# A change to a kernel

A Trainium2 kernel in raw Bass. Each change is traced through the code before it is run; then its result is given, and at the end why.

## The inputs

The reference program's inputs, by name, type and shape:

~~~text
L0_attn_x: float32 [2, 1024, 256]
L0_attn_norm_w: float32 [256]
L0_attn_norm_b: float32 [256]
L0_attn_x_proj_w: float32 [256, 256]
L0_attn_dt_proj_w: float32 [256, 128]
L0_attn_dt_proj_b: float32 [256]
L0_attn_A_log: float32 [256, 64]
L0_attn_D_param: float32 [256]
L0_attn_out_proj_w: float32 [256, 256]
L0_ffn_gate_w: float32 [64, 256]
L0_ffn_gate_bias: float32 [64]
L0_ffn_w_up_shared: float32 [256, 512]
L0_ffn_w_down_shared: float32 [512, 256]
L0_ffn_w1_experts: float32 [64, 256, 128]
L0_ffn_w2_experts: float32 [64, 128, 256]
~~~

## The kernel

This version passes the check below. Parts that the changes do not touch are left out, as marked.

~~~python
import numpy as np
import concourse.bass as bass
from concourse import mybir
from contextlib import ExitStack
P = 128
T = 2048
NBATCH = 2
L = T // NBATCH
D = 256
N = 64
RANK = 128
PERIOD = 64
EXPERTS, TOPK, GROUPS, TOPG = 64, 6, 8, 4
INTER, SHARED = 128, 512
SCALE = 2.5
EPS = 1e-5
BIG = 1e30
TT = T // P
BLK = 8
CH = D // BLK
PAIRS = CH // 2
SL = NBATCH * PAIRS
GRP = 8
PRE = 1
NPRE = PRE * SL
LATE = (BLK - 1) * SL + 8
COMB = 9
MPI = 15
MBUF = 3
NPAIR = MPI * (BLK - 1 - PRE)
NMT = 2 * NPAIR
NXT = NMT + 4
DLEAD, GLEAD, ULEAD = 2, 4, 3
SUB = 4
NPK = 4
NGS = 6
GSLEAD = 8
YSTEP = (0, 3, 6, 8, 10, 12, 14, 16, 16)
assert LATE == (BLK - 1) * SL + GSLEAD and NMT >= (T * TOPK + EXPERTS * (P - 1)) // P
PARTS = 3
ROWS = PARTS * 2 * SUB
RING = 12
def state_space_and_experts(nc, x, xprojT, dtT, vecs, A_l, outT, gateT, gbias, w_up, w_down, w_exp, out):
    f32, bf16 = mybir.dt.float32, mybir.dt.bfloat16
    i32, u32 = mybir.dt.int32, mybir.dt.uint32
    ALU, ACT, AX = mybir.AluOpType, mybir.ActivationFunctionType, mybir.AxisListType
    ctx = ExitStack()
    with ctx:
        def sb(name, shape, dt=f32):
            return ctx.enter_context(nc.sbuf_tensor(name, shape, dt))
        def sem(name):
            return ctx.enter_context(nc.semaphore(name))
        parts_d = nc.dram_tensor("parts_d", (2, PARTS, D, T), bf16, kind="Internal").ap()
        xg_d = nc.dram_tensor("xg_d", (NXT * P, D), f32, kind="Internal").ap()
        xs_d = nc.dram_tensor("xs_d", (T, D), f32, kind="Internal").ap()
        yg_d = nc.dram_tensor("yg_d", (NMT * P, D), f32, kind="Internal").ap()
        g_d = nc.dram_tensor("g_d", (D, NBATCH, L), f32, kind="Internal").ap()
        ys_d = nc.dram_tensor("ys_d", (D, NBATCH, L), f32, kind="Internal").ap()
        map_d = nc.dram_tensor("map_d", (2 * P, 1), u32, kind="Internal").ap()
        X = sb("X", [P, TT, D])
        XN = sb("XN", [P, TT, D])
# ... lines 62 to 65 left out
        emap = sb("emap", [1, 2 * P], u32)
# ... lines 67 to 69 left out
        B2 = sb("B2", [P, T])
        CB = sb("CB", [P, NBATCH, PERIOD, 32])
        H = sb("H", [P, 2 * GRP, L])
        U = sb("U", [P, 4, L])
        GS = sb("GS", [P, 2, L])
        PK = sb("PK", [P, NPK, 512], bf16)
        sel = sb("sel", [P, SUB, P], bf16)
        YS = sb("YS", [P, 2, P])
        XG = sb("XG", [P, MBUF, 2, D])
        WE = sb("WE", [P, MBUF, 2, 2 * INTER + D])
        W1 = WE[:, :, :, 0:2 * INTER].rearrange("p a u (k i) -> p a u k i", k=2)
        W2 = WE[:, :, :, 2 * INTER:]
        XT = sb("XT", [P, 2, 2, P])
        RL = sb("RL", [P, 2, P])
        AS = sb("AS", [P, 2, P])
        YO = sb("YO", [P, MBUF, 2, D])
        ps = ctx.enter_context(nc.psum_tensor("ps", [P, 8, 512], f32))
# ... lines 87 to 97 left out
        prt = H[:, 15, :].bitcast(bf16).rearrange("p (a t) -> p a t", a=2)
        XN2 = H[:, 8:12, :].rearrange("p a (b c) -> p (a b) c", c=D)
        prt3 = GS[:, :, :].rearrange("p a t -> p (a t)").bitcast(bf16).rearrange("p (a t) -> p a t", a=4)
        gslot = [X[:, 4 * n:4 * n + 4, :].rearrange("p a d -> p (a d)") for n in range(4)] + [GS[:, 0, :], GS[:, 1, :]]
        wup = WE[:, 0, :, :]
        wdn = WE[:, 1, :, :].rearrange("p u (k m) -> p (u k) m", k=2)
        hid = [WE[:, 2, 0, :], WE[:, 2, 1, :], XG[:, 0, :, :].rearrange("p u d -> p (u d)"),
# ... lines 105 to 111 left out
        OH = [H[:, 8 + k // 2, k % 2 * 512:(k % 2 + 1) * 512].bitcast(bf16) for k in range(TOPK)]
# ... lines 113 to 137 left out
        zeros_stored = sem("zeros_stored")
# ... lines 139 to 170 left out
        dt_bcast = sem("dt_bcast")
        g_bcast = sem("g_bcast")
        a_ready = sem("a_ready")
        g_used = sem("g_used")
        u_pool = sem("u_pool")
# ... lines 176 to 194 left out
        s_pk = [sem(f"parts_loaded{n}") for n in range(NPK)]
        s_gs = [sem(f"g_rows_loaded{n}") for n in range(NGS)]
        g_stored = sem("g_stored")
        sel_ready = sem("sel_ready")
        s_ys = [sem(f"y_stored{b}") for b in range(2)]
        s_mx = [sem(f"moe_loaded{b}") for b in range(MBUF)]
        s_mo = [sem(f"moe_stored{b}") for b in range(MBUF)]
# ... lines 202 to 204 left out
        def row(n):
            return WE[:, n % RING // 4, n % 4 // 2, n % 2 * D:(n % 2 + 1) * D]
        def at_least_0(value):
            return max(value, 0) if isinstance(value, int) else value
        def vector_tile(i):
            return i < NPRE or i >= LATE or i % 4 == 3
        def on_gpsimd(it, c):
            return not vector_tile(it * SL + c) if isinstance(it, int) else c % 4 != 3
        def by_gpsimd(it, c):
            if isinstance(it, int):
                return sum(not vector_tile(i) for i in range(it * SL + c))
            return (it - PRE) * (SL // 4 * 3) + c // 4 * 3 + min(c % 4, 3)
        def by_vector(it, c):
            if isinstance(it, int):
                return sum(vector_tile(i) for i in range(it * SL + c))
            return NPRE + (it - PRE) * (SL // 4) + c // 4
        def gs_slot(it, c):
            return by_gpsimd(it if isinstance(it, int) else PRE, c) % NGS
        def two_g(it, c):
            return isinstance(it, int) and (it * SL + c < NPRE or it * SL + c >= LATE)
        def half_g(it, c):
            return not two_g(it, c) and not on_gpsimd(it, c)
        def a_tile(c):
            return ps[:, 2 * (c % 2):2 * (c % 2) + 2, :].rearrange("p a c -> p (a c)")
        def beyond(it, c):
            return isinstance(it, int) and it * SL + c >= BLK * SL
        block = ctx.enter_context(nc.Block())
        JOBS = ([("xnT", q, "act") for q in range(8)] + [("logit", q, "act") for q in range(2)]
# ... lines 233 to 235 left out
        JN = {(k, q): n for n, (k, q, _) in enumerate(JOBS)}
        def job_bank(n):
            return n % 8 if n < 32 else 2 + (n - 32) % 6
        assert JN["dpre", 3] == 25 and JN["dt", 0] == 32
        SH_CUT = (14, 28, 2 * TT)
        STORED = [0, 6, 12, 18]
        def evac_no(n):
            return sum(1 for _, _, c in JOBS[:n + 1] if c == JOBS[n][2])
        @block.sync
        def _(sp):
# ... lines 246 to 258 left out
            for c in range(0, NXT, 8):
                n = min(8, NXT - c)
                sp.dma_start(zr[:, c:c + n, :], CB[:, :, :, :].rearrange("p b r m -> p (b r m)")[:, 0:n * D].rearrange("p (a d) -> p a d", d=D))\
                    .then_inc(zeros_stored, 16)
            sp.wait_ge(map_ready, 1)
            for c in range(2):
                sp.dma_start(map_d[c * P:(c + 1) * P, :],
                             mapv[:, c:c + 1]).then_inc(map_stored, 16)
            sp.wait_ge(map_stored, 32)
            sp.dma_start(emap[:, :], map_d.rearrange("a b -> b a")).then_inc(map_loaded, 16)
            sp.wait_ge(map_loaded, 16)
            def load_rates(block_no, b):
                sp.dma_start(Acur[:, b, :], Aneg[:, bass.ds(block_no * PAIRS, PAIRS)]).then_inc(s_acur[b], 16)
            def load_sub(block_no, q):
                b, ch = q // (PAIRS // SUB), q % (PAIRS // SUB) * 2 * SUB
                for g in range(4):
                    t0 = b * L + 512 * (g % 2)
                    sp.dma_start(PK[32 * g:32 * g + ROWS, q % NPK, :],
                                 parts_d[g // 2, :, bass.ds(block_no * CH + ch, 2 * SUB), t0:t0 + 512])\
                        .then_inc(s_pk[q % NPK], 16)
            def load_g(block_no, c, slot_no):
                b, pair = c // PAIRS % NBATCH, c % PAIRS
                for d2 in (1, 0):
                    sp.dma_start(gslot[slot_no][d2 * N:(d2 + 1) * N, :],
                                 g_d[bass.ds(block_no * CH + 2 * pair + d2, 1), b, :].broadcast_to((N, L)))\
                        .then_inc(s_gs[slot_no], 16)
            for q in range(4):
                h, b = q // 2, q % 2
                if q == 3:
# ... lines 288 to 295 left out
                for kind in range(2):
                    sp.wait_ge(split_ready, 2 * q + kind + 1)
                    for a in range(PARTS):
                        src = (prt[:, kind, :] if a == 2 else prt3[:, 2 * kind + a, :])
                        sp.dma_start(parts_d[kind, a, h * P:(h + 1) * P, b * L:(b + 1) * L], src)\
                            .then_inc(parts_stored, 16)
                    if kind == 1:
                        sp.dma_start(g_d[h * P:(h + 1) * P, b, :], dtg[:, 1, :]).then_inc(g_stored, 16)
            sp.wait_ge(parts_stored, 16 * 24)
            sp.wait_ge(g_stored, 16 * 4)
            sp.wait_ge(xs_stored, 16)
            def load_expert(m, par):
                sp.dma_start(XG[:, par, :, :],
                             xg_d[bass.ds(m * 2 * P, 2 * P), :].rearrange("(u p) d -> p u d", p=P))\
                    .then_inc(s_mx[par], 16)
                for u in range(2):
                    e = sp.value_load(emap[0:1, bass.ds(m * 2 + u, 1)], min_val=0, max_val=EXPERTS - 1)
                    sp.dma_start(WE[:, par, u, :],
                                 w_exp[bass.ds(e, 1)].rearrange("e p n -> (e p) n")).then_inc(s_mx[par], 16)
            def store_group(F, blk, s):
                par = s // GRP % 2
                sp.wait_ge(y_evac, F + 1)
                b, half = (s // PAIRS), (s // GRP) % 2
                for d2 in range(2):
                    dst = ys_d.rearrange("(k w g q) b (r c) -> k w b q r g c", k=BLK, w=2, q=2, r=PERIOD)
                    dst = dst[bass.ds(blk, 1), half, b, d2].rearrange("k r g c -> (k r) g c")
                    src = YS[d2:P - 1 + d2:2, par, :].rearrange("r (g c) -> r g c", g=GRP)
                    sp.dma_start(dst, src).then_inc(s_ys[par], 16)
            def body(it, moe):
                for s in range(SL):
                    if s % PAIRS == 0:
                        if not beyond(it, s + PAIRS):
                            sp.wait_ge(scan_done, it * SL + s)
                            load_rates(it + s // PAIRS, 1 - s // PAIRS)
                    if s % SUB == 0:
                        q = s // SUB + NPK - 1
                        if not beyond(it, q * SUB):
                            sp.wait_ge(dt_bcast, at_least_0(it * SL + (q - NPK + 1) * SUB))
                            load_sub(it + q // (SL // SUB), q % (SL // SUB))
                    c = s + GSLEAD
                    if not beyond(it, c) and on_gpsimd(it, c):
                        n = by_gpsimd(it, c)
                        sp.wait_ge(xs_stored, 16)
                        if not isinstance(n, int) or n >= NGS:
                            sp.wait_ge(u_pool, n - (NGS - 3))
                        load_g(it + c // SL, c % SL, gs_slot(it, c))
                    if s % GRP == GRP - 1:
                        F = it * 4 + s // GRP - 1
                        if not (isinstance(F, int) and F < 0):
                            ps_, pblk = ((s - GRP), it) if s >= GRP else (s - GRP + SL, it - 1)
                            store_group(F, pblk, ps_)
                    if moe:
                        j = (s - 1) // 2
                        if s % 2 == 1 and j < MPI:
                            m = (it - PRE) * MPI + j
                            sp.wait_ge(moe_L2, m + 1)
                            load_expert(m + 2, (j + 2) % MBUF)
                        j = s // 2 - 2 if s % 2 == 0 else MPI - 1 if s == SL - 1 else -1
                        if j >= 0:
                            m = (it - PRE) * MPI + j
                            sp.wait_ge(moe_out, m + 3)
                            sp.dma_start(yg_d[bass.ds(m * 2 * P, 2 * P), :].rearrange("(u p) d -> p u d", p=P),
                                         YO[:, j % MBUF, :, :]).then_inc(s_mo[j % MBUF], 16)
            for it in range(PRE):
                body(it, False)
            sp.wait_ge(scattered, 16 * TT * TOPK)
            for m in range(MBUF - 1):
                load_expert(m, m)
            with sp.Fori(PRE, BLK - 1) as it:
                body(it, True)
            sp.dma_start(XN[:, :, :], xs_d.rearrange("(k p) d -> p k d", p=P)).then_inc(x_again, 16)
            sp.wait_ge(u_pool, by_gpsimd(BLK, 0) + 2)
            sp.dma_start(wo, outT).then_inc(wend_in, 16)
            body(BLK - 1, False)
            sp.wait_ge(y_filled, BLK * 4 - 1)
            for par in range(2):
                sp.wait_ge(s_ys[par], 32 * ((BLK * 4 - par) // 2))
            sp.dma_start(H[:, 4:6, :], ys_d[0:P, :, :]).then_inc(s_yT, 16)
            store_group(BLK * 4 - 1, BLK - 1, SL - GRP)
            for par in range(2):
                sp.wait_ge(s_ys[par], 32 * (BLK * 4 // 2))
            sp.wait_ge(s_yT, 16)
            sp.dma_start(H[:, 6:8, :], ys_d[P:2 * P, :, :]).then_inc(s_yT, 16)
# ... lines 379 to 381 left out
            for par in range(2):
                sp.wait_ge(s_os[par], 16 * TT // 2)
            for par in range(MBUF):
                sp.wait_ge(s_mo[par], 16 * (NPAIR // MBUF + 1))
                sp.wait_ge(s_mx[par], 48 * len(range(par, NPAIR + MBUF - 1, MBUF)))
        @block.gpsimd
        def _(pool):
            nc.gpsimd.memset(CB[:, :, :, :], 0.0).then_inc(zero_set, 1)
            nc.gpsimd.memset(ident[:, :], 0.0).then_inc(pchain, 1)
            nc.gpsimd.memset(sel[:, :, :], 0.0).then_inc(pchain, 1)
            pool.wait_ge(pchain, 1)
            nc.gpsimd.affine_select(out=ident[:, :], in_=ident[:, :], compare_op=ALU.not_equal, fill=1.0,
                                    base=0, pattern=[[-1, P]], channel_multiplier=1).then_inc(consts, 1)
            nc.gpsimd.memset(tri, 1.0).then_inc(pchain, 1)
            nc.gpsimd.memset(ltri, 1.0).then_inc(pchain, 1)
            nc.gpsimd.memset(onesb, 1.0).then_inc(consts, 1)
            nc.gpsimd.memset(U[:, 0, 0:1], 0.0).then_inc(u_pool, 2)
            nc.gpsimd.memset(U[:, 0, 1:2], 0.0).then_inc(moe_L2, 1)
            nc.gpsimd.memset(U[:, 0, 2:3], 0.0).then_inc(moe_out, 2)
            for par in range(MBUF):
                nc.gpsimd.memset(U[:, 0, 3 + par:4 + par], 0.0).then_inc(s_mo[par], 16)
            nc.gpsimd.iota(iota_e, pattern=[[1, EXPERTS]], base=0, channel_multiplier=0,
                           allow_small_or_imprecise_dtypes=True).then_inc(consts, 1)
# ... lines 405 to 411 left out
            nc.gpsimd.affine_select(out=ltri, in_=ltri, compare_op=ALU.is_gt, fill=0.0, base=0,
                                    pattern=[[1, P]], channel_multiplier=-1).then_inc(consts, 1)
            pool.wait_ge(consts, 6)
            for a in range(PARTS):
                for g in range(4):
                    pool.wait_ge(sel_ready, 4 * a + g)
                    v = sel[32 * g:32 * g + 32, :, :].rearrange("p j (h n) -> p j h n", h=2)
                    nc.gpsimd.affine_select(out=v, in_=v, compare_op=ALU.not_equal, fill=1.0, base=-2 * SUB * a,
                                            pattern=[[-2, SUB], [-1, 2], [0, N]], channel_multiplier=1)\
                        .then_inc(sel_ready, 1)
            pool.wait_ge(sel_ready, 4 * PARTS)
            def scatter(k, t):
                pool.indirect_dma_start(xg_d, bass.IndirectOffsetOnAxis(ap=slot[:, k, t:t + 1].bitcast(u32), axis=0),
                                        XN[:, t, :], None).then_inc(scattered, 16)
            def body(it):
                for s in range(SL):
                    c = s + GLEAD
                    if not beyond(it, c) and on_gpsimd(it, c):
                        pool.wait_ge(s_gs[gs_slot(it, c)], (by_gpsimd(it, c) - gs_slot(it, c)) * 32 // NGS + 32)
                        pool.wait_ge(scan_done, it * SL + c - 3)
                        b = c // PAIRS % NBATCH
                        nc.gpsimd.tensor_tensor(U[:, c % 4, :], gslot[gs_slot(it, c)], B2[:, b * L:(b + 1) * L],
                                                ALU.mult).then_inc(u_pool, 1)
            def add_shared(first, last):
                for t in range(first, last):
                    pool.wait_ge(sh_copied, t + 1)
                    nc.gpsimd.tensor_tensor(X[:, t, :], shared_out[t % 2], X[:, t, :], ALU.add).then_inc(sh_ready, 1)
            add_shared(0, TT - 4)
            pool.wait_ge(slots_ready, 1)
            pool.wait_ge(zeros_stored, 16 * ((NXT + 7) // 8))
            for k in range(TOPK):
                for t in range(TT):
                    scatter(k, t)
# ... lines 445 to 450 left out
            body(BLK - 1)
            for par in range(MBUF):
                pool.wait_ge(s_mo[par], 16 * (NPAIR // MBUF + 1))
            pool.wait_ge(s_mx[(NPAIR + 1) % MBUF], 48 * ((NPAIR + 1) // MBUF + 1))
            pool.wait_ge(s_mx[NPAIR % MBUF], 48 * (NPAIR // MBUF + 1))
            for t in range(TT):
                for k in range(TOPK):
                    n = t * TOPK + k
                    pool.wait_ge(comb, at_least_0(n - RING + 1))
                    pool.indirect_dma_start(row(n), None, yg_d,
                                            bass.IndirectOffsetOnAxis(ap=slot[:, k, t:t + 1].bitcast(u32), axis=0))\
                        .then_inc(s_g[n % RING], 16)
        @block.scalar
        def _(act):
            for ln in range(2):
                act.wait_ge(stats_ready, ln + 1)
                nc.scalar.activation(rstd[:, :], rtmp[:, 0, :], ACT.Sqrt).then_inc(sqrt_ready, 1)
            for q in range(8):
                act.wait_ge(job_done, JN["xnT", q] + 1)
                h, g4 = q % 2, q // 2
                nc.scalar.copy(xnT[:, h, 512 * g4:512 * g4 + 512], ps[:, job_bank(JN["xnT", q]), :])\
                    .then_inc(act_evac, 1)
            for q in range(2):
                n = JN["logit", q]
                act.wait_ge(job_done, n + 1)
                nc.scalar.activation(U[:, 2, q * 512:(q + 1) * 512], ps[:, job_bank(n), :], ACT.Exp, scale=-1.0)\
                    .then_inc(act_evac, 1)
# ... lines 478 to 512 left out
            def decay(it, c):
                b, pair = c // PAIRS % NBATCH, c % PAIRS
                if pair == 0:
                    act.wait_ge(s_acur[b], (it + c // SL + 1) * 16)
                act.wait_ge(dt_bcast, it * SL + c + 1)
                nc.scalar.activation(a_tile(c), a_tile(c), ACT.Exp, scale=Acur[:, b, pair:pair + 1]).then_inc(a_ready, 1)
            def evac_group(F, par):
                if isinstance(F, int) and F < 0:
                    return
                act.wait_ge(y_filled, F + 1)
                act.wait_ge(s_ys[par], at_least_0((F - par) * 16))
                nc.scalar.copy(YS[:, par, :], ps[:, 7, 0:P]).then_inc(y_evac, 1)
            def body(it, moe):
                for s in range(SL):
                    if not beyond(it, s + DLEAD):
                        decay(it, s + DLEAD)
                    j = s // 2
                    m = (it - PRE) * MPI + j
                    if moe and s % 2 == 0 and 1 <= j <= MPI:
                        act.wait_ge(moe_L1, m)
                        nc.scalar.activation(RL[:, :, :], ps[:, 4, 0:2 * P].rearrange("p (u t) -> p u t", u=2), ACT.Relu)\
                            .then_inc(moe_relu, 1)
                        act.wait_ge(moe_relu, m)
                        act.wait_ge(moe_L2, m)
                        nc.scalar.activation(AS[:, :, :], RL[:, :, :], ACT.Square).then_inc(moe_sq, 1)
                    if moe and s % 2 == 0 and j < MPI:
                        act.wait_ge(moe_T, m + 1)
                        nc.scalar.copy(XT[:, :, :, :].rearrange("p u k t -> p (u k t)"), ps[:, 6, :]).then_inc(moe_xT, 1)
                    if moe and s % 2 == 1 and 1 <= j <= MPI:
                        act.wait_ge(moe_L2, m + 1)
                        act.wait_ge(s_mo[(j - 1) % MBUF], (it - PRE) * (16 * MPI // MBUF) + (j - 1) // MBUF * 16 + 16)
                        nc.scalar.copy(YO[:, (j - 1) % MBUF, :, :].rearrange("p u d -> p (u d)"), ps[:, 6, :])\
                            .then_inc(moe_out, 1)
                    if s % GRP == GRP - 1:
                        evac_group(it * 4 + s // GRP - 1, (s // GRP - 1) % 2)
            for c in range(DLEAD):
                decay(0, c)
# ... lines 550 to 556 left out
        def _(dve):
            count = [0]
            def link(ins):
                count[0] += 1
                ins.then_inc(chain, 1)
                dve.wait_ge(chain, count[0])
            V = nc.vector
            def layernorm(src, dst, ln):
                for k in range(TT):
                    if ln == 0 and k == 0:
# ... lines 567 to 646 left out
                dve.wait_ge(oh_ready, k + 1)
                link(V.tensor_tensor(ra, OH[k], sc, ALU.mult))
                link(V.tensor_reduce(wn[:, :, k], t64(ra), AX.X, ALU.add))
            dve.wait_ge(zeros_stored, 16 * ((NXT + 7) // 8))
            for b in range(2):
                n = JN["C", b]
                dve.wait_ge(job_done, n + 1)
# ... lines 654 to 663 left out
            for q in range(4):
                n = JN["prefix", q]
                dve.wait_ge(job_done, n + 1)
                dst = pos if q < 2 else tot
                V.tensor_copy(dst[:, 512 * (q % 2):512 * (q % 2) + 512], ps[:, job_bank(n), :]).then_inc(dve_evac, 1)
            dve.wait_ge(dve_evac, evac_no(JN["prefix", 3]))
            run = t64(rb)
# ... lines 671 to 725 left out
            dve.wait_ge(split_ready, 8)
            dve.wait_ge(slots_ready, 1)
            def product(it, c, k):
                b, v = c // PAIRS % NBATCH, by_vector(it, c)
                if two_g(it, c):
                    dve.wait_ge(g_bcast, 2 * v + 2)
                    V.tensor_tensor(U[:, c % 4, :].rearrange("p (a c) -> p a c", a=2), ps[:, 4:6, :],
                                    B2[:, b * L:(b + 1) * L].rearrange("p (a c) -> p a c", a=2), ALU.mult)\
                        .then_inc(g_used, 2)
                else:
                    dve.wait_ge(g_bcast, 2 * v + k + 1)
                    V.tensor_tensor(U[:, c % 4, 512 * k:512 * k + 512], ps[:, 5, :],
                                    B2[:, b * L + 512 * k:b * L + 512 * k + 512], ALU.mult).then_inc(g_used, 1)
            def scan(it, s):
                i = it * SL + s
                if isinstance(it, int) and i == GRP:
                    dve.wait_ge(parts_stored, 16 * 24)
                    dve.wait_ge(g_stored, 16 * 4)
                if s % GRP == 0:
                    dve.wait_ge(y_filled, at_least_0(it * 4 + s // GRP - 1))
                if on_gpsimd(it, s):
                    dve.wait_ge(u_pool, by_gpsimd(it, s) + 3)
                else:
                    dve.wait_ge(g_used, 2 * by_vector(it, s) + 2)
                dve.wait_ge(a_ready, i + 1)
                V.tensor_tensor_scan(H[:, (s // GRP % 2) * GRP + s % GRP, :],
                                     a_tile(s), U[:, s % 4, :], 0.0, ALU.mult, ALU.add).then_inc(scan_done, 1)
            def body(it, moe):
                for s in range(SL):
                    scan(it, s)
                    if not beyond(it, s + ULEAD - 1) and half_g(it, s + ULEAD - 1):
                        product(it, s + ULEAD - 1, 1)
                    if not beyond(it, s + ULEAD) and not on_gpsimd(it, s + ULEAD):
                        product(it, s + ULEAD, 0)
                    if isinstance(it, int) and it == BLK - 1 and s >= COMB:
                        for n in range(TT * TOPK * (s - COMB) // (SL - COMB), TT * TOPK * (s - COMB + 1) // (SL - COMB)):
                            combine(n)
            def combine(n):
                t, k = n // TOPK, n % TOPK
                dve.wait_ge(s_g[n % RING], 16 * (n // RING + 1))
                if n:
                    dve.wait_ge(comb, n)
                else:
                    dve.wait_ge(x_again, 16)
                V.scalar_tensor_tensor(XN[:, t, :], row(n), wn[:, t, k:k + 1], XN[:, t, :], ALU.mult, ALU.add)\
                    .then_inc(comb, 1)
# ... lines 772 to 795 left out
        def _(pe):
# ... lines 797 to 876 left out
            def y_rows(F, s, first, last):
                b = s // PAIRS
                hb = H[:, (s // GRP % 2) * GRP:(s // GRP % 2) * GRP + GRP, :]\
                    .rearrange("p g (c r) -> p g c r", r=PERIOD)
                if first == 0:
                    pe.wait_ge(scan_done, (F + 1) * GRP)
                    pe.wait_ge(y_evac, F)
                for i in range(first, last):
                    for j in range(4):
                        o = ps[32 * j:32 * j + 32, 7, 0:P].rearrange("p (g c) -> p g c", g=GRP)
                        ins = mm(o, CB[:, b, 16 * j + i, :], hb[:, :, :, 16 * j + i], start=(i == 0), stop=(i == 15))
                if last == 16:
                    ins.then_inc(y_filled, 1)
            def parts_for(it, c):
                q = c // SUB
                pe.wait_ge(s_pk[q % NPK], (it * (SL // SUB // NPK) + q // NPK + 1) * 64)
            def spread(g, c, bank):
                return mm(ps[:, bank, :], sel[32 * g:32 * g + ROWS, c % SUB, :],
                          PK[32 * g:32 * g + ROWS, c // SUB % NPK, :], start=True, stop=True)
            def bcast_dt(it, c):
                parts_for(it, c)
                pe.wait_ge(scan_done, at_least_0(it * SL + c - 1))
                spread(0, c, 2 * (c % 2))
                spread(1, c, 2 * (c % 2) + 1).then_inc(dt_bcast, 1)
            def bcast_g(it, c, k):
                v = by_vector(it, c)
                parts_for(it, c)
                if isinstance(it, int) and it * SL + c == LATE:
                    pe.wait_ge(moe_relu, NPAIR)
                if two_g(it, c):
                    pe.wait_ge(g_used, 2 * v)
                    spread(2, c, 4)
                    spread(3, c, 5).then_inc(g_bcast, 2)
                else:
                    pe.wait_ge(g_used, 2 * v + k)
                    spread(2 + k, c, 5).then_inc(g_bcast, 1)
            def body(it, moe):
                for s in range(SL):
                    j = s // 2
                    m = (it - PRE) * MPI + j
                    par = j % MBUF
                    if not beyond(it, s + DLEAD):
                        bcast_dt(it, s + DLEAD)
                    if moe and s % 2 == 0 and 1 <= j <= MPI:
                        pe.wait_ge(moe_xT, m)
                        for u in range(2):
                            for k in range(2):
                                ins = mm(ps[:, 4, u * P:(u + 1) * P], W1[:, (j - 1) % MBUF, u, k, :], XT[:, u, k, :],
                                         start=(k == 0), stop=(k == 1))
                        ins.then_inc(moe_L1, 1)
                    if moe and s % 2 == 1 and 1 <= j <= MPI:
                        pe.wait_ge(moe_sq, m)
                        pe.wait_ge(moe_xT, m + (j < MPI))
                        for u in range(2):
                            ins = mm(ps[:, 6, u * D:(u + 1) * D], AS[:, u, :], W2[:, (j - 1) % MBUF, u, :],
                                     start=True, stop=True)
                        ins.then_inc(moe_L2, 1)
                    F = it * 4 + s // GRP - 1
                    if not (isinstance(F, int) and F < 0) and s % GRP < GRP - 1:
                        y_rows(F, (s // GRP * GRP - GRP) % SL, YSTEP[s % GRP], YSTEP[s % GRP + 1])
                    if moe and s % 2 == 0 and j < MPI:
                        pe.wait_ge(s_mx[par], (m - par) * 16 + 48)
                        pe.wait_ge(moe_out, m + 1 + (j == 0))
                        for n in range(4):
                            ins = nc.tensor.transpose(ps[:, 6, n * P:(n + 1) * P],
                                                      XG[:, par, n // 2, n % 2 * P:(n % 2 + 1) * P], ident[:, :])
                        ins.then_inc(moe_T, 1)
                    if not beyond(it, s + GLEAD - 1) and half_g(it, s + GLEAD - 1):
                        bcast_g(it, s + GLEAD - 1, 1)
                    if not beyond(it, s + GLEAD) and not on_gpsimd(it, s + GLEAD):
                        bcast_g(it, s + GLEAD, 0)
            pe.wait_ge(sel_ready, 12)
            bcast_g(0, 0, 0)
            for c in range(DLEAD):
                bcast_dt(0, c)
# ... lines 952 to 956 left out
                body(it, True)
            body(BLK - 1, False)
            y_rows(BLK * 4 - 1, SL - GRP, 0, 16)
            pe.wait_ge(g_used, 2 * by_vector(BLK, 0))
            pe.wait_ge(wend_in, 16)
            pe.wait_ge(z2_ready, 4)
            for t in range(TT):
                pe.wait_ge(out_ready, at_least_0(t - 3))
                b = t // 8
                for h in range(2):
# ... lines 967 to 969 left out
def kernel(**inputs):
# ... lines 971 to 974 left out
    wp = np.concatenate([wp[:RANK], wp[RANK:RANK + N], wp[RANK:RANK + N], wp[RANK + N:], wp[RANK + N:]])
    def rows(m):
        return m.reshape(2, P, -1).transpose(1, 0, 2)
    arrays = {
# ... lines 979 to 993 left out
    args = [nc.dram_tensor(k, v.shape, mybir.dt.from_np(v.dtype), kind="ExternalInput").ap() for k, v in arrays.items()]
    args.append(nc.dram_tensor("out_dram", (T, D), mybir.dt.float32, kind="ExternalOutput").ap())
# ... lines 996 to 999 left out
~~~

## The check

Each version is built for the chip and then run in the instruction-level simulator with its race detector on. The run must end, and the outputs must be finite and agree with the reference within bounds. A version can fail by a data race, a semaphore race, a deadlock, NaN or inf, wrong values, a read of memory that it has not written, or a refusal by the build. The simulator fills memory that was never written with NaN and refuses most reads of bytes that still belong to an earlier tile.

## Change 1, to the kernel above

~~~diff
--- before.py
+++ after.py
@@ -23,7 +23,7 @@
 GRP = 8
 PRE = 1
 NPRE = PRE * SL
-LATE = (BLK - 1) * SL + 8
+LATE = (BLK - 1) * SL + 7
 COMB = 9
 MPI = 15
 MBUF = 3
@@ -33,10 +33,10 @@
 DLEAD, GLEAD, ULEAD = 2, 4, 3
 SUB = 4
 NPK = 4
-NGS = 6
+NGS = 4
 GSLEAD = 8
 YSTEP = (0, 3, 6, 8, 10, 12, 14, 16, 16)
-assert LATE == (BLK - 1) * SL + GSLEAD and NMT >= (T * TOPK + EXPERTS * (P - 1)) // P
+assert LATE == (BLK - 1) * SL + GSLEAD - 1 and NMT >= (T * TOPK + EXPERTS * (P - 1)) // P
 PARTS = 3
 ROWS = PARTS * 2 * SUB
 RING = 12
@@ -50,7 +50,7 @@
             return ctx.enter_context(nc.sbuf_tensor(name, shape, dt))
         def sem(name):
             return ctx.enter_context(nc.semaphore(name))
-        parts_d = nc.dram_tensor("parts_d", (2, PARTS, D, T), bf16, kind="Internal").ap()
+        pk_d = nc.dram_tensor("pk_d", (NBATCH * D // (2 * SUB), P, 512), bf16, kind="Internal").ap()
         xg_d = nc.dram_tensor("xg_d", (NXT * P, D), f32, kind="Internal").ap()
         xs_d = nc.dram_tensor("xs_d", (T, D), f32, kind="Internal").ap()
         yg_d = nc.dram_tensor("yg_d", (NMT * P, D), f32, kind="Internal").ap()
@@ -98,7 +98,7 @@
         prt = H[:, 15, :].bitcast(bf16).rearrange("p (a t) -> p a t", a=2)
         XN2 = H[:, 8:12, :].rearrange("p a (b c) -> p (a b) c", c=D)
         prt3 = GS[:, :, :].rearrange("p a t -> p (a t)").bitcast(bf16).rearrange("p (a t) -> p a t", a=4)
-        gslot = [X[:, 4 * n:4 * n + 4, :].rearrange("p a d -> p (a d)") for n in range(4)] + [GS[:, 0, :], GS[:, 1, :]]
+        gslot = [X[:, 4 * n:4 * n + 4, :].rearrange("p a d -> p (a d)") for n in range(NGS)]
         wup = WE[:, 0, :, :]
         wdn = WE[:, 1, :, :].rearrange("p u (k m) -> p (u k) m", k=2)
         hid = [WE[:, 2, 0, :], WE[:, 2, 1, :], XG[:, 0, :, :].rearrange("p u d -> p (u d)"),
@@ -195,6 +195,8 @@
         s_pk = [sem(f"parts_loaded{n}") for n in range(NPK)]
         s_gs = [sem(f"g_rows_loaded{n}") for n in range(NGS)]
         g_stored = sem("g_stored")
+        g_copied = sem("g_copied")
+        s_we = [sem(f"experts_loaded{b}") for b in range(MBUF)]
         sel_ready = sem("sel_ready")
         s_ys = [sem(f"y_stored{b}") for b in range(2)]
         s_mx = [sem(f"moe_loaded{b}") for b in range(MBUF)]
@@ -218,14 +220,60 @@
             if isinstance(it, int):
                 return sum(vector_tile(i) for i in range(it * SL + c))
             return NPRE + (it - PRE) * (SL // 4) + c // 4
-        def gs_slot(it, c):
-            return by_gpsimd(it if isinstance(it, int) else PRE, c) % NGS
+        def by_dma(it, c):
+            if isinstance(it, int):
+                return sum(not vector_tile(i) and i % 2 == 0 for i in range(it * SL + c))
+            return (it - PRE) * (SL // 2) + (c + 1) // 2
+        def by_act(it, c):
+            if isinstance(it, int):
+                return sum(not vector_tile(i) and i % 4 == 1 for i in range(it * SL + c))
+            return (it - PRE) * (SL // 4) + (c + 2) // 4
+        def dma_slot(c):
+            return c // 2 % NGS
+        def act_slot(c):
+            return c // 4 % 2
+        def g_rows_dma(it, c):
+            return on_gpsimd(it, c) and c % 2 == 0
+        def g_copy_act(it, c):
+            return on_gpsimd(it, c) and c % 4 == 1
         def two_g(it, c):
             return isinstance(it, int) and (it * SL + c < NPRE or it * SL + c >= LATE)
         def half_g(it, c):
             return not two_g(it, c) and not on_gpsimd(it, c)
         def a_tile(c):
             return ps[:, 2 * (c % 2):2 * (c % 2) + 2, :].rearrange("p a c -> p (a c)")
+        def copy_step(i, k):
+            return (29, 30)[k] if i == NPRE + 1 else i - (7, 5)[k]
+        def g_order():
+            order = []
+            for step in range(-GLEAD, BLK * SL):
+                for i, k in ((step + 2, 1), (step + 4, 0)):
+                    if NPRE <= i < LATE and i % 4 == 3:
+                        order.append((i, k))
+                if 0 <= step + GLEAD < BLK * SL and two_g(0, step + GLEAD):
+                    order.append((step + GLEAD, 0))
+                for i in range(step, step + 10):
+                    for k in range(2):
+                        if NPRE <= i < LATE and i % 4 == 1 and copy_step(i, k) == step:
+                            order.append((i, k))
+            return order
+        G_NO = {}
+        spread_no = used = copied = 0
+        for i, k in g_order():
+            spread_no += 2 if two_g(0, i) else 1
+            G_NO[i, k] = spread_no, used, copied
+            used += 2 if two_g(0, i) else i % 4 == 3
+            copied += not two_g(0, i) and i % 4 == 1
+        G_USED, G_COPIED = used, copied
+        def g_counts(it, c, k):
+            if isinstance(it, int):
+                return G_NO[it * SL + c, k]
+            base = G_NO[3 * SL + c, k]
+            return tuple((it - 3) * (SL * n // 2) + v for n, v in zip((2, 1, 1), base))
+        def copies(it, s):
+            n = it * SL + s if isinstance(it, int) else 3 * SL + s
+            return [(k, i - n + s) for i in range(n, n + 10) for k in (1, 0)
+                    if NPRE <= i < LATE and i % 4 == 1 and copy_step(i, k) == n]
         def beyond(it, c):
             return isinstance(it, int) and it * SL + c >= BLK * SL
         block = ctx.enter_context(nc.Block())
@@ -270,18 +318,15 @@
             def load_rates(block_no, b):
                 sp.dma_start(Acur[:, b, :], Aneg[:, bass.ds(block_no * PAIRS, PAIRS)]).then_inc(s_acur[b], 16)
             def load_sub(block_no, q):
-                b, ch = q // (PAIRS // SUB), q % (PAIRS // SUB) * 2 * SUB
-                for g in range(4):
-                    t0 = b * L + 512 * (g % 2)
-                    sp.dma_start(PK[32 * g:32 * g + ROWS, q % NPK, :],
-                                 parts_d[g // 2, :, bass.ds(block_no * CH + ch, 2 * SUB), t0:t0 + 512])\
-                        .then_inc(s_pk[q % NPK], 16)
-            def load_g(block_no, c, slot_no):
+                sub = q // (PAIRS // SUB) * (D // (2 * SUB)) + q % (PAIRS // SUB)
+                sp.dma_start(PK[:, q % NPK, :],
+                             pk_d[bass.ds(block_no * (PAIRS // SUB) + sub, 1)].rearrange("s (c r) t -> (s r) c t", r=16))\
+                    .then_inc(s_pk[q % NPK], 16)
+            def load_g(block_no, c):
                 b, pair = c // PAIRS % NBATCH, c % PAIRS
-                for d2 in (1, 0):
-                    sp.dma_start(gslot[slot_no][d2 * N:(d2 + 1) * N, :],
-                                 g_d[bass.ds(block_no * CH + 2 * pair + d2, 1), b, :].broadcast_to((N, L)))\
-                        .then_inc(s_gs[slot_no], 16)
+                sp.dma_start(gslot[dma_slot(c)],
+                             g_d[bass.ds(block_no * CH + 2 * pair, 2), b, :].unsqueeze(1).broadcast_to((2, N, L)))\
+                    .then_inc(s_gs[dma_slot(c)], 16)
             for q in range(4):
                 h, b = q // 2, q % 2
                 if q == 3:
@@ -297,7 +342,9 @@
                     sp.wait_ge(split_ready, 2 * q + kind + 1)
                     for a in range(PARTS):
                         src = (prt[:, kind, :] if a == 2 else prt3[:, 2 * kind + a, :])
-                        sp.dma_start(parts_d[kind, a, h * P:(h + 1) * P, b * L:(b + 1) * L], src)\
+                        dst = pk_d.rearrange("s (c k f a) t -> (s c) k f a t", k=2, f=2, a=4)
+                        c0 = b * D + h * P
+                        sp.dma_start(dst[c0:c0 + P, kind, :, a], src.rearrange("p (f t) -> p f t", f=2))\
                             .then_inc(parts_stored, 16)
                     if kind == 1:
                         sp.dma_start(g_d[h * P:(h + 1) * P, b, :], dtg[:, 1, :]).then_inc(g_stored, 16)
@@ -305,13 +352,14 @@
             sp.wait_ge(g_stored, 16 * 4)
             sp.wait_ge(xs_stored, 16)
             def load_expert(m, par):
+                es = [sp.value_load(emap[0:1, bass.ds(m * 2 + u, 1)], min_val=0, max_val=EXPERTS - 1)
+                      for u in range(2)]
                 sp.dma_start(XG[:, par, :, :],
                              xg_d[bass.ds(m * 2 * P, 2 * P), :].rearrange("(u p) d -> p u d", p=P))\
                     .then_inc(s_mx[par], 16)
                 for u in range(2):
-                    e = sp.value_load(emap[0:1, bass.ds(m * 2 + u, 1)], min_val=0, max_val=EXPERTS - 1)
                     sp.dma_start(WE[:, par, u, :],
-                                 w_exp[bass.ds(e, 1)].rearrange("e p n -> (e p) n")).then_inc(s_mx[par], 16)
+                                 w_exp[bass.ds(es[u], 1)].rearrange("e p n -> (e p) n")).then_inc(s_we[par], 16)
             def store_group(F, blk, s):
                 par = s // GRP % 2
                 sp.wait_ge(y_evac, F + 1)
@@ -333,12 +381,12 @@
                             sp.wait_ge(dt_bcast, at_least_0(it * SL + (q - NPK + 1) * SUB))
                             load_sub(it + q // (SL // SUB), q % (SL // SUB))
                     c = s + GSLEAD
-                    if not beyond(it, c) and on_gpsimd(it, c):
-                        n = by_gpsimd(it, c)
+                    if not beyond(it, c) and g_rows_dma(it, c):
+                        n = by_gpsimd(it, c - 2 * NGS)
                         sp.wait_ge(xs_stored, 16)
-                        if not isinstance(n, int) or n >= NGS:
-                            sp.wait_ge(u_pool, n - (NGS - 3))
-                        load_g(it + c // SL, c % SL, gs_slot(it, c))
+                        if not isinstance(n, int) or it * SL + c - 2 * NGS >= NPRE:
+                            sp.wait_ge(u_pool, n + 3)
+                        load_g(it + c // SL, c % SL)
                     if s % GRP == GRP - 1:
                         F = it * 4 + s // GRP - 1
                         if not (isinstance(F, int) and F < 0):
@@ -383,7 +431,8 @@
                 sp.wait_ge(s_os[par], 16 * TT // 2)
             for par in range(MBUF):
                 sp.wait_ge(s_mo[par], 16 * (NPAIR // MBUF + 1))
-                sp.wait_ge(s_mx[par], 48 * len(range(par, NPAIR + MBUF - 1, MBUF)))
+                sp.wait_ge(s_mx[par], 16 * len(range(par, NPAIR + MBUF - 1, MBUF)))
+                sp.wait_ge(s_we[par], 32 * len(range(par, NPAIR + MBUF - 1, MBUF)))
         @block.gpsimd
         def _(pool):
             nc.gpsimd.memset(CB[:, :, :, :], 0.0).then_inc(zero_set, 1)
@@ -427,10 +476,14 @@
                 for s in range(SL):
                     c = s + GLEAD
                     if not beyond(it, c) and on_gpsimd(it, c):
-                        pool.wait_ge(s_gs[gs_slot(it, c)], (by_gpsimd(it, c) - gs_slot(it, c)) * 32 // NGS + 32)
+                        rows = gslot[dma_slot(c)] if g_rows_dma(it, c) else GS[:, act_slot(c), :]
+                        if g_rows_dma(it, c):
+                            pool.wait_ge(s_gs[dma_slot(c)], (by_dma(it, c) - dma_slot(c)) * 16 // NGS + 16)
+                        else:
+                            pool.wait_ge(g_copied, 2 * by_act(it, c) + 2)
                         pool.wait_ge(scan_done, it * SL + c - 3)
                         b = c // PAIRS % NBATCH
-                        nc.gpsimd.tensor_tensor(U[:, c % 4, :], gslot[gs_slot(it, c)], B2[:, b * L:(b + 1) * L],
+                        nc.gpsimd.tensor_tensor(U[:, c % 4, :], rows, B2[:, b * L:(b + 1) * L],
                                                 ALU.mult).then_inc(u_pool, 1)
             def add_shared(first, last):
                 for t in range(first, last):
@@ -451,8 +504,9 @@
             body(BLK - 1)
             for par in range(MBUF):
                 pool.wait_ge(s_mo[par], 16 * (NPAIR // MBUF + 1))
-            pool.wait_ge(s_mx[(NPAIR + 1) % MBUF], 48 * ((NPAIR + 1) // MBUF + 1))
-            pool.wait_ge(s_mx[NPAIR % MBUF], 48 * (NPAIR // MBUF + 1))
+            for n in range(NPAIR, NPAIR + 2):
+                pool.wait_ge(s_mx[n % MBUF], 16 * (n // MBUF + 1))
+                pool.wait_ge(s_we[n % MBUF], 32 * (n // MBUF + 1))
             for t in range(TT):
                 for k in range(TOPK):
                     n = t * TOPK + k
@@ -543,6 +597,11 @@
                         act.wait_ge(s_mo[(j - 1) % MBUF], (it - PRE) * (16 * MPI // MBUF) + (j - 1) // MBUF * 16 + 16)
                         nc.scalar.copy(YO[:, (j - 1) % MBUF, :, :].rearrange("p u d -> p (u d)"), ps[:, 6, :])\
                             .then_inc(moe_out, 1)
+                    for k, c in copies(it, s):
+                        act.wait_ge(g_bcast, g_counts(it, c, k)[0])
+                        if k == 0 and not (isinstance(it, int) and it * SL + c - 8 < NPRE):
+                            act.wait_ge(u_pool, by_gpsimd(it, c - 8) + 3)
+                        nc.scalar.copy(GS[:, act_slot(c), 512 * k:512 * k + 512], ps[:, 5, :]).then_inc(g_copied, 1)
                     if s % GRP == GRP - 1:
                         evac_group(it * 4 + s // GRP - 1, (s // GRP - 1) % 2)
             for c in range(DLEAD):
@@ -726,14 +785,13 @@
             dve.wait_ge(split_ready, 8)
             dve.wait_ge(slots_ready, 1)
             def product(it, c, k):
-                b, v = c // PAIRS % NBATCH, by_vector(it, c)
+                b = c // PAIRS % NBATCH
+                dve.wait_ge(g_bcast, g_counts(it, c, k)[0])
                 if two_g(it, c):
-                    dve.wait_ge(g_bcast, 2 * v + 2)
                     V.tensor_tensor(U[:, c % 4, :].rearrange("p (a c) -> p a c", a=2), ps[:, 4:6, :],
                                     B2[:, b * L:(b + 1) * L].rearrange("p (a c) -> p a c", a=2), ALU.mult)\
                         .then_inc(g_used, 2)
                 else:
-                    dve.wait_ge(g_bcast, 2 * v + k + 1)
                     V.tensor_tensor(U[:, c % 4, 512 * k:512 * k + 512], ps[:, 5, :],
                                     B2[:, b * L + 512 * k:b * L + 512 * k + 512], ALU.mult).then_inc(g_used, 1)
             def scan(it, s):
@@ -753,8 +811,8 @@
             def body(it, moe):
                 for s in range(SL):
                     scan(it, s)
-                    if not beyond(it, s + ULEAD - 1) and half_g(it, s + ULEAD - 1):
-                        product(it, s + ULEAD - 1, 1)
+                    if not beyond(it, s + 1) and half_g(it, s + 1):
+                        product(it, s + 1, 1)
                     if not beyond(it, s + ULEAD) and not on_gpsimd(it, s + ULEAD):
                         product(it, s + ULEAD, 0)
                     if isinstance(it, int) and it == BLK - 1 and s >= COMB:
@@ -899,16 +957,17 @@
                 spread(0, c, 2 * (c % 2))
                 spread(1, c, 2 * (c % 2) + 1).then_inc(dt_bcast, 1)
             def bcast_g(it, c, k):
-                v = by_vector(it, c)
                 parts_for(it, c)
                 if isinstance(it, int) and it * SL + c == LATE:
                     pe.wait_ge(moe_relu, NPAIR)
+                _, used, copied = g_counts(it, c, k)
+                pe.wait_ge(g_used, used)
+                if not isinstance(copied, int) or copied:
+                    pe.wait_ge(g_copied, copied)
                 if two_g(it, c):
-                    pe.wait_ge(g_used, 2 * v)
                     spread(2, c, 4)
                     spread(3, c, 5).then_inc(g_bcast, 2)
                 else:
-                    pe.wait_ge(g_used, 2 * v + k)
                     spread(2 + k, c, 5).then_inc(g_bcast, 1)
             def body(it, moe):
                 for s in range(SL):
@@ -917,8 +976,13 @@
                     par = j % MBUF
                     if not beyond(it, s + DLEAD):
                         bcast_dt(it, s + DLEAD)
+                    if not beyond(it, s + 2) and half_g(it, s + 2):
+                        bcast_g(it, s + 2, 1)
+                    if not beyond(it, s + GLEAD) and half_g(it, s + GLEAD):
+                        bcast_g(it, s + GLEAD, 0)
                     if moe and s % 2 == 0 and 1 <= j <= MPI:
                         pe.wait_ge(moe_xT, m)
+                        pe.wait_ge(s_we[(j - 1) % MBUF], (m - 1 - (j - 1) % MBUF) // MBUF * 32 + 32)
                         for u in range(2):
                             for k in range(2):
                                 ins = mm(ps[:, 4, u * P:(u + 1) * P], W1[:, (j - 1) % MBUF, u, k, :], XT[:, u, k, :],
@@ -935,16 +999,16 @@
                     if not (isinstance(F, int) and F < 0) and s % GRP < GRP - 1:
                         y_rows(F, (s // GRP * GRP - GRP) % SL, YSTEP[s % GRP], YSTEP[s % GRP + 1])
                     if moe and s % 2 == 0 and j < MPI:
-                        pe.wait_ge(s_mx[par], (m - par) * 16 + 48)
+                        pe.wait_ge(s_mx[par], (m - par) // MBUF * 16 + 16)
                         pe.wait_ge(moe_out, m + 1 + (j == 0))
                         for n in range(4):
                             ins = nc.tensor.transpose(ps[:, 6, n * P:(n + 1) * P],
                                                       XG[:, par, n // 2, n % 2 * P:(n % 2 + 1) * P], ident[:, :])
                         ins.then_inc(moe_T, 1)
-                    if not beyond(it, s + GLEAD - 1) and half_g(it, s + GLEAD - 1):
-                        bcast_g(it, s + GLEAD - 1, 1)
-                    if not beyond(it, s + GLEAD) and not on_gpsimd(it, s + GLEAD):
+                    if not beyond(it, s + GLEAD) and two_g(it, s + GLEAD):
                         bcast_g(it, s + GLEAD, 0)
+                    for k, c in copies(it, s):
+                        bcast_g(it, c, k)
             pe.wait_ge(sel_ready, 12)
             bcast_g(0, 0, 0)
             for c in range(DLEAD):
@@ -957,7 +1021,8 @@
                 body(it, True)
             body(BLK - 1, False)
             y_rows(BLK * 4 - 1, SL - GRP, 0, 16)
-            pe.wait_ge(g_used, 2 * by_vector(BLK, 0))
+            pe.wait_ge(g_used, G_USED)
+            pe.wait_ge(g_copied, G_COPIED)
             pe.wait_ge(wend_in, 16)
             pe.wait_ge(z2_ready, 4)
             for t in range(TT):
~~~

### Trace

1. The hunks in order.
- `LATE` 232→231, `NGS` 6→4, the assert follows.
- `parts_d` becomes `pk_d` (64, 128, 512).
- `gslot` is now four X slots only; `GS` is freed for ScalarE copies.
- New semaphores `g_copied`, `s_we[3]`.
- New counters `by_dma`, `by_act`, `copy_step`, `g_order`, `G_NO`, `g_counts`, `copies`.
- `load_sub` is one DMA; `load_g` is one DMA, even tiles only; the split stores go to `pk_d`.
- `load_expert` puts weights on `s_we`; final waits follow.
- Pool reads X slots or `GS`; ScalarE copies bank 5 to `GS`.
- `product(…,1)` moves from `s + 2` to `s + 1`.
- On PE, half spreads move before the MoE work, k=1 from step c-3 to c-2; copy spreads are added; the tail waits change.

2. Constants: PAIRS=16, SL=32, NPRE=32, 256 tiles in all. Tile 231 is 3 mod 4, so it was a vector tile already; it only turns from half into `two_g`. The last Pool tiles are 228, 229, 230. The bank 4 guard `if ... it * SL + c == LATE: pe.wait_ge(moe_relu, NPAIR)` moves with LATE to the first late `two_g` tile and waits for all 90 Relus.

3. `pk_d` layout. Store view `"s (c k f a) t -> (s c) k f a t"`: c has 8 values, row index b*256+h*128+p. Load view `"s (c r) t -> (s r) c t"`, r=16: partition r*8+c = 32*(2k+f)+8a+c. Group g=2k+f starts at 32g and part a at 8a, matching `sel`. Only a=0..2 is written; partitions 32g+24..31 carry unwritten DRAM. Is that consumed? `spread` takes `PK[32 * g:32 * g + ROWS` with ROWS=24, so no arithmetic sees it. The copy itself still moves unwritten bytes; the Trainium skill does not say how such a copy is judged, so this stays a smaller risk.

4. Shapes: `load_sub` pairs [128,512] with [16,8,512]; `load_g` pairs [128,1024] with [2,64,1024]. The element counts agree (65,536 and 131,072) and flattening gives the wanted order, with partition = d2*64+n. No printed line shows the builder refusing unequal ranks. Open, minor.

5. X slots. Tile c uses c//2%4, reuse distance 8 tiles. SP waits `u_pool` ≥ by_gpsimd(c-8)+3. `u_pool` starts at 2, so tile c-8's product makes exactly that value. Pool's wait for tile 36: by_dma=2, slot 2, value 16. Tile 40: by_dma=4, slot 0, value 32. Good.

6. `GS` slots. Copy steps: tile 33 at 29 and 30, tile 37 at 30 and 32, tile 41 at 34 and 36. Slots are 0, 1, 0. The 41,k=0 copy waits `by_gpsimd(33)+3` = 4, reached by Pool's product of 33. Pool for 33 waits `g_copied` ≥ 2. The earlier use of `GS` as `prt3`: DVE's scan 8 waits parts_stored 384, PE's step 29 waits scan_done 30, and ScalarE waits g_bcast, so the copies come after the stores.

7. Counts. PE order from step 29: 33k0, 33k1, 37k0, 35k0, 37k1, 35k1. `g_order` lists the same. Before 35k0: used 64, copied 3. Before 99k0: used 64+32=96, copied 35. The difference per block pair matches 16 used and 16 copied per block, with 32 spreads. The formula based on block 3 therefore holds in blocks 1 to 6. Each spread into bank 5 waits for the previous consumer, so bank 5 has one user at a time.

8. Deadlock? PE step 33's 35k1 waits for ScalarE's copy of 37k1 at step 32, which needs PE step 32 only. PE step 36's 41k1 waits for DVE's product of 39k0 after scan 36, which needs decay 36 from PE step 34. No cycle turns up.

9. Experts. `s_mx` gains 16 and `s_we` 32 per load; PE waits both, the weights before L1. Loads are m=0..91; Pool's tail waits cover n=90 and 91. This closes.

10. PK reuse, with the moved spread. SP: `sp.wait_ge(dt_bcast, at_least_0(it * SL + (q - NPK + 1) * SUB))`, then a DMA over all of `PK[:, q % NPK, :]`. This wait stands for "all readers of group q-4 are done". In the old body the k=1 spread of the last tile c of a group was issued at the end of step c-3, before `bcast_dt(c)` at step c-2. Now step c-2 reads: `bcast_dt(it, s + DLEAD)`, then `bcast_g(it, s + 2, 1)`. Half tiles are 3 mod 4, so c is always the last tile of its group. The increment that frees the slot comes before the last read of it.

11. Does some other wait cover it in the MoE blocks? At local s=4, SP has passed local s=3: `sp.wait_ge(moe_L2, m + 1)` with j=1. That value comes from PE's L2 at local step 3, after the spread at step 1. PSUM writes land in issue order on TensorE, as the Trainium skill's PSUM page states, so the spread is finished. The same holds for s=4k: L2 at step 4k-1 against a spread at 4k-3. At s=0 the `moe_out` wait at s=31 covers tile 31's spread at step 29. These blocks are ordered.

12. Does it hold in `body(BLK - 1, False)`, which has no MoE waits? Tile 227: local c=3, q=0, PK slot 0, half (227 < 231). At PE step 225, `bcast_dt` raises dt_bcast to 228, then `spread(3, c, 5)` reads `PK[96:120, 0, :]`. SP at local s=4: q=4, slot 0, waits dt_bcast ≥ 224+4 = 228, then overwrites `PK[:, 0, :]`.

13. What else precedes that DMA on SP? `u_pool` ≥ by_gpsimd(BLK,0)+2 means Pool's product of 230, which needs scan_done ≥ 227. Scan 226 needs decay 226, from PE step 224. Pool's 229 needs the copy of 229k1, also PE step 224. At s=0 SP waits scan_done 224 and dt_bcast 224. Tiles 232 onward are vector tiles, so `load_g` adds no wait; the first `store_group` is at s=7. None of these requires `g_bcast` of 227k1 or anything PE does after step 225's `bcast_dt`. Product 227,1 comes on DVE after scan 226 and SP never waits for it. The read and the DMA write are unordered.

14. Timing probably lets PE win, since Pool's product delays SP, so values would likely be right. A detector of orderings has no edge to find, however. Ranking: the PK race at tile 227 is the firmest fault; the unequal DMA shapes and unwritten `pk_d` rows are possible but unsupported. Forecast: a data race on PK slot 0 in the last block.

Verdict before the run: it fails with a data race (chance of passing: 27 in 100).

### Result

The version produced NaN or inf.

~~~text
NonfiniteError: pk_d has 16384 nan elements, 25%
~~~

## Trying a fix

Step 3's unwritten rows: one `pk_d` load has 65,536 elements; its 32 rows with a=3, 512 wide, are the 16384 NaN, 25%. Zeros must be stored there. Also, `parts_for` expects 64 where one load now gives 16, and steps 10 to 13 name the PK race.

~~~diff
--- before.py
+++ after.py
@@ -197,4 +197,5 @@
         g_stored = sem("g_stored")
         g_copied = sem("g_copied")
+        pads_stored = sem("pads_stored")
         s_we = [sem(f"experts_loaded{b}") for b in range(MBUF)]
         sel_ready = sem("sel_ready")
@@ -305,4 +306,8 @@
             sp.wait_ge(zero_set, 1)
             zr = xg_d.rearrange("(a p) d -> p a d", p=P)
+            pads = pk_d.rearrange("s (n a) t -> (s n) a t", a=4)[:, 3, :].rearrange("(p n) t -> p n t", p=P)
+            sp.dma_start(pads, CB[:, :, :, :].rearrange("p b r m -> p (b r m)").bitcast(bf16).rearrange("p (n t) -> p n t", t=512))\
+                .then_inc(pads_stored, 16)
+            sp.wait_ge(pads_stored, 16)
             for c in range(0, NXT, 8):
                 n = min(8, NXT - c)
@@ -948,5 +953,5 @@
             def parts_for(it, c):
                 q = c // SUB
-                pe.wait_ge(s_pk[q % NPK], (it * (SL // SUB // NPK) + q // NPK + 1) * 64)
+                pe.wait_ge(s_pk[q % NPK], (it * (SL // SUB // NPK) + q // NPK + 1) * 16)
             def spread(g, c, bank):
                 return mm(ps[:, bank, :], sel[32 * g:32 * g + ROWS, c % SUB, :],
@@ -975,8 +980,8 @@
                     m = (it - PRE) * MPI + j
                     par = j % MBUF
+                    if not beyond(it, s + 2) and half_g(it, s + 2):
+                        bcast_g(it, s + 2, 1)
                     if not beyond(it, s + DLEAD):
                         bcast_dt(it, s + DLEAD)
-                    if not beyond(it, s + 2) and half_g(it, s + 2):
-                        bcast_g(it, s + 2, 1)
                     if not beyond(it, s + GLEAD) and half_g(it, s + GLEAD):
                         bcast_g(it, s + GLEAD, 0)
~~~

`CB` viewed as bf16 holds exactly the 1,048,576 pad elements. Its store ends before the counted zero stores, so waits on `zeros_stored` also protect `CB`. The count of 16 lets PE start. With the k=1 spread first, `dt_bcast` covers the last PK read; that spread needs only the product after scan c-3, so no cycle arises. Left: a rejected view of `pk_d`, a wait in left-out lines, or another fault the NaN hid. Chance of passing: 77 in 100.

The patched version passed the check.

The run confirms the three mends together, in the simulator and not on a chip; none was run alone. The zeros, the count of 16 and the earlier spread cure by the code. The forecast's "needs only the product after scan c-3" is false: 35k1 also waits `g_copied` ≥ 4, so for the copy of 37k1. Given up: SP's first `xg_d` store waits for the pad store, and at a half tile's step c-2 the `dt_bcast` increment now comes behind the waits of the k=1 spread. SP waiting on `g_bcast` could order the slot too.

## Why change 1 failed

The check's own terms decide the first fault: a DMA that copies unwritten bytes reads them, whether or not arithmetic follows. The patch gives them a value but changes no result, since `spread` stops at ROWS 24; for this failure only the checker objects. Before the change the load copied ROWS written rows per group from `parts_d`.

A second fault lay behind it, a hang by the code that no run showed alone. A wait for at least a count needs that many increments, and none of them may depend on what the waiting engine does after the wait. Four DMAs of 16 made 64 per load; one DMA makes 16.

The third is the PK slot. An increment does not vouch for work issued after it on TensorE. Before the change the k=1 spread came at the end of step c-3, ahead of the `dt_bcast` increment of step c-2; the patch puts it ahead again.

The trace in hindsight. Step 3 found the cause, then set it aside because no matmul consumes the rows. The check already says that unwritten memory holds NaN, and every load reads those rows on every schedule. Step 14 still called it "possible but unsupported" and ranked the PK race above it.

Step 8's "No cycle turns up" is false. No step visited `(it * (SL // SUB // NPK) + q // NPK + 1) * 64`. The first load of slot 0 gives 16, and SP's next load into it waits `dt_bcast` ≥ 4, which PE cannot raise while it waits for 64.

The PK race of steps 10 to 13 holds by the code, but no run reported it. The patched version removes it: PE step 225 issues the k=1 spread of tile 227 before the increment that brings `dt_bcast` to 228, so SP's unchanged wait covers that read.

To carry over. When several partial loads become one padded load, check that, under a check like this one, every padding byte it copies is written first, even if nothing computes on it, and recount each wait on its semaphore against the new number of DMAs.
